# A change to a kernel

A Trainium2 kernel in Tile. Each change is traced through the code before it is run; then its result is given, and at the end why.

## The kernel

This version passes the check below. Parts that the changes do not touch are left out, as marked.

~~~python
import math
from contextlib import ExitStack
import concourse.bass as bass
import concourse.tile as tile
from concourse import mybir
from concourse.masks import make_identity
from concourse._compat import with_exitstack
F32 = mybir.dt.float32
F32R = mybir.dt.float32r
I32 = mybir.dt.int32
F16 = mybir.dt.float16
BF16 = mybir.dt.bfloat16
# ... lines 13 to 16 left out
PSUM = bass.MemoryType.PSUM
DRAM = bass.MemoryType.DRAM
B, C, L = 4, 96, 4096
HW = 64
NL = 2
DS = 16
DIN = 192
DTR = 6
TC = 512
NCH = L // TC
H = 192
NI, NJ = 128, 32
CT = C + 2
HID = 384
NHC = HID // 128
EPS = 1e-5
_V_LNG, _V_LNB = 0, 2
_V_GPB, _V_FUSB, _V_BNG, _V_BNB, _V_L1B = 4, 5, 6, 7, 8
_V_ATT = 9
_NV = _V_ATT + 2 * 8
def _load(nc, pool, src, shape, name, dtype=F32):
    t = pool.tile(shape, dtype, name=name, tag=name)
    nc.sync.dma_start(t, src)
    return t
# ... lines 41 to 70 stand in the diff
    nc.gpsimd.memset(mean1, 1.0 / C)
    sel = wp.tile([128, 4, 128], F32R, name="sel", tag="sel")
    nc.vector.tensor_copy(sel, selF)
    aneg = wp.tile([128, NL * 24], F32, name="aneg", tag="aneg")
    nc.scalar.activation(aneg, a_log, AF.Exp)
    nc.vector.tensor_scalar(aneg, aneg, -1.0, None, ALU.mult)
    p_w = ps_mm.tile([128, TC], F32, name="p_w", tag="mm")
    of_w = wp.tile([128, 2, C], F32, name="of_w", tag="of_w")
    for h in range(2):
        nc.tensor.matmul(p_w[:, h * C : (h + 1) * C], out_wT[:, h, :], fus_w, start=True, stop=True)
# ... lines 81 to 91 stand in the diff
        nc.vector.tensor_tensor(t, cw, ig[:, None, 0:DIN].to_broadcast([C + 1, 4, DIN]), ALU.mult)
        wk.append(t)
        t = wp.tile([C + 1, DIN], F32, name=f"wz{l}", tag=f"wz{l}")
        nc.vector.tensor_copy(t, ig[:, DIN:])
        wz.append(t)
    hst, hn_buf = {}, {}
    for l in range(NL):
        for pr in range(2):
            hst[pr, l] = wp.tile([128, 48], F32, name=f"hst{pr}_{l}", tag=f"hst{pr}_{l}")
            nc.gpsimd.memset(hst[pr, l], 0.0)
        for b in range(B):
            hn_buf[b, l] = wp.tile([C + 1, 3 + TC], F32, name=f"hn{b}_{l}", tag=f"hn{b}_{l}")
            nc.gpsimd.memset(hn_buf[b, l][:, 0:3], 0.0)
            nc.gpsimd.memset(hn_buf[b, l][C:, 3:], 1.0)
# ... lines 106 to 153 stand in the diff
        nc.vector.tensor_scalar(vh, ve, -0.5, None, ALU.mult)
        for _ in range(3):
            nc.gpsimd.tensor_tensor(a, r, r, ALU.mult)
# ... lines 157 to 171 stand in the diff
                    r[:, n * 4 + j : n * 4 + j + 1].to_broadcast([128, C]),
                    ident,
# ... lines 174 to 315 stand in the diff
        st = k * 16 + r * 4
        nc.scalar.copy(hst[pr, l][:, st : st + 4], hss[g][:, :, TC - 1])
    def reduce(g):
        unit, k, r, h = steps[2 * g]
        if r == 0:
            pys[unit, k] = ps_y.tile([128, TC], F32, name=f"py_{name(2 * g)}", tag="py")
        hc = hcs.pop(g)
        for i in range(4):
            nc.tensor.matmul(
                pys[unit, k][32 * i : 32 * i + 32], red[:, r, :], hc[:, i, :], start=(r == 0), stop=(r == 3)
# ... lines 326 to 406 stand in the diff
    r = pool.tile(shape, F32, name=f"{name}_r", tag="rs_r")
    nc.scalar.activation(r, ve, AF.Sqrt)
    nc.vector.reciprocal(r, r)
    a = pool.tile(shape, F32, name=f"{name}_a", tag="rs_a")
    nc.vector.tensor_tensor(a, r, r, ALU.mult)
    nc.vector.tensor_tensor(a, a, ve, ALU.mult)
    nc.vector.tensor_scalar(a, a, -0.5, 1.5, ALU.mult, ALU.add)
    nc.vector.tensor_tensor(r, r, a, ALU.mult)
    return r
_TURN = (56, 12, 41, 16, 19, 58, 70, 74, 11, 5, 77, 93, 66, 79, 22)
_QUAD = tuple((32 * u + s) % C for u in range(3) for s in (24, 11, 94, 4, 10))
_ORBITS = (
    ((1, 8), (3, 11), (6, 13)), ((3, 8), (3, 13), (8, 13)), ((0, 4), (5, 9), (10, 14)), ((0, 2), (5, 7), (10, 12)),
# ... lines 420 to 423 left out
NE = len(_EDGES)
NR = len(_TURN)
def _features(ctx, tc, io, w, fd, fstats, xstats, p2, tok):
    nc = tc.nc
    wp = ctx.enter_context(tc.tile_pool(name="nw", bufs=1))
    work = ctx.enter_context(tc.tile_pool(name="nwork", bufs=2))
    feat = ctx.enter_context(tc.tile_pool(name="nfeat", bufs=2))
    big = ctx.enter_context(tc.tile_pool(name="nbig", bufs=1))
    ps = ctx.enter_context(tc.tile_pool(name="nps", bufs=2, space=PSUM))
    ps_y = ctx.enter_context(tc.tile_pool(name="npsy", bufs=3, space=PSUM))
    ps_t = ctx.enter_context(tc.tile_pool(name="npst", bufs=2, space=PSUM))
# ... lines 435 to 438 left out
    def small(name, n=B):
        return work.tile([C, n], F32, name=name, tag=name)
    xmv = work.tile([C, B, 2], F32, name="xmv", tag="xmv")
    fmv = work.tile([C, B, 2], F32, name="fmv", tag="fmv")
    for b in range(B):
        nc.vector.bn_aggr(xmv[:, b, :], xstats[:, b])
        nc.vector.bn_aggr(fmv[:, b, :], fstats[:, b])
    p_g = ps.tile([C, B], F32, name="p_g", tag="ps")
    nc.tensor.matmul(p_g, gp_w, xmv[:, :, 0], start=True, stop=True)
    gp = small("gp")
    nc.scalar.activation(gp, p_g, AF.Relu, bias=vec[:, _V_GPB : _V_GPB + 1])
    p_c = ps.tile([C, B], F32, name="p_c", tag="ps")
    nc.tensor.matmul(p_c, fus_g, gp, start=True, stop=True)
    cb = small("cb")
    nc.vector.tensor_scalar(cb, p_c, vec[:, _V_FUSB : _V_FUSB + 1], None, ALU.add)
    mb = small("mb")
    nc.vector.tensor_tensor(mb, fmv[:, :, 0], cb, ALU.add)
    mu = small("mu", 1)
    nc.vector.tensor_reduce(mu, mb, AX.X, ALU.add)
    nc.vector.tensor_scalar(mu, mu, 1.0 / B, None, ALU.mult)
    dv = small("dv")
    nc.vector.tensor_scalar(dv, mb, mu, None, ALU.subtract)
    nc.vector.tensor_tensor(dv, dv, dv, ALU.mult)
    nc.vector.tensor_tensor(dv, dv, fmv[:, :, 1], ALU.add)
    var = small("var", 1)
    nc.vector.tensor_reduce(var, dv, AX.X, ALU.add)
    nc.vector.tensor_scalar(var, var, 1.0 / B, None, ALU.mult)
# ... lines 466 to 469 left out
    nc.vector.tensor_scalar(shf, cb, mu, scl, ALU.subtract, ALU.mult)
    nc.vector.tensor_scalar(shf, shf, vec[:, _V_BNB : _V_BNB + 1], None, ALU.add)
    wk = wp.tile([128, NE, C], F32, name="wk", tag="wk")
    bias = vec[:, _V_L1B : _V_L1B + 1]
    def weights():
        for k0 in range(0, NE, 10):
            n = min(10, NE - k0)
            ld = {}
            for m in ("bw1", "bm1", "bw2", "bm2"):
                ld[m] = work.tile([128, 10, C], F32, name=f"{m}_{k0}", tag="rows")
                nc.sync.dma_start(ld[m][:, :n, :], io[m][:, k0 : k0 + n, :])
                if m == "bm1":
                    nc.gpsimd.tensor_tensor(wk[:, k0 : k0 + n, :], ld["bw1"][:, :n], ld["bm1"][:, :n], ALU.mult)
                if m == "bm2":
                    nc.gpsimd.tensor_tensor(ld["bw2"][:, :n], ld["bw2"][:, :n], ld["bm2"][:, :n], ALU.mult)
                yield
            nc.gpsimd.tensor_tensor(wk[:, k0 : k0 + n, :], wk[:, k0 : k0 + n, :], ld["bw2"][:, :n], ALU.add)
# ... lines 487 to 490 left out
    def norms(b):
# ... lines 492 to 494 left out
        gst = work.tile([C, NCH, 6], F32, name=f"gst{b}", tag="gst")
        def fetch(ch):
            xt = work.tile([C, TC], F32, name=f"xr_{b}_{ch}", tag="xr", bufs=4)
            nc.sync.dma_start(xt, io["x"][b, :, ch * TC : (ch + 1) * TC])
            nc.sync.dma_start(f[:, ch * TC : (ch + 1) * TC], fd[b][:, ch * TC : (ch + 1) * TC])
            xts.append(xt)
        for ch in range(3):
            fetch(ch)
        yield
        for ch in range(NCH):
            fc = f[:, ch * TC : (ch + 1) * TC]
            nc.scalar.activation(fc, fc, AF.Identity, bias=shf[:, b : b + 1], scale=scl)
            if ch + 3 < NCH:
                fetch(ch + 3)
            yield
            nc.vector.tensor_tensor(fc, fc, xts[ch], ALU.add)
            yield
            nc.vector.bn_stats(gst[:, ch, :], fc)
        gmv = small(f"gmv{b}", 2)
        nc.vector.bn_aggr(gmv, gst)
        p_m = ps.tile([C, 1], F32, name=f"p_m{b}", tag="ps")
        nc.tensor.matmul(p_m, grp, gmv[:, 0:1], start=True, stop=True)
        gm = small(f"gm{b}", 1)
        nc.scalar.copy(gm, p_m)
        yield
        dd = small(f"dd{b}", 1)
        nc.vector.tensor_tensor(dd, gmv[:, 0:1], gm, ALU.subtract)
        nc.vector.scalar_tensor_tensor(dd, dd, dd, gmv[:, 1:2], ALU.mult, ALU.add)
        p_v = ps.tile([C, 1], F32, name=f"p_v{b}", tag="ps")
        nc.tensor.matmul(p_v, grp, dd, start=True, stop=True)
        yield
        gr = _rsqrt(nc, work, p_v, [C, 1], f"gn{b}")
# ... lines 527 to 530 left out
        yield
        NY = 16
        for y0 in range(0, HW, NY):
            ya, ye = y0 + 1 if y0 else 0, min(y0 + NY + 1, HW)
            nc.scalar.activation(gpad[:, ya + 1 : ye + 1, 1 : HW + 1], f3[:, ya:ye], AF.Identity, bias=gs, scale=gr)
            yield
            rows = work.tile([C, NY + 2, HW], F32, name=f"rows{b}_{y0}", tag="rows")
            g = gpad[:, y0 : y0 + NY + 2, :]
            nc.vector.tensor_tensor(rows, g[:, :, 0:HW], g[:, :, 1 : HW + 1], ALU.add)
            yield
            nc.vector.tensor_tensor(rows, rows, g[:, :, 2 : HW + 2], ALU.add)
            yield
            pt = work.tile([C, NY, HW], F32, name=f"pt{b}_{y0}", tag="pt")
            nc.vector.tensor_tensor(pt, rows[:, 0:NY, :], rows[:, 1 : NY + 1, :], ALU.add)
            yield
            nc.vector.tensor_tensor(pt, pt, rows[:, 2 : NY + 2, :], ALU.add)
# ... lines 547 to 550 left out
            yield
    def copies(b, q):
        got = []
        for r in range(NR):
            t = work.tile([128, TC], F32, name=f"cp_{b}_{q}_{r}", tag=f"cp{r}")
            cols = slice(q * TC, (q + 1) * TC)
            nc.sync.dma_start(t[0:C], p2[b][_TURN[r] : _TURN[r] + C, cols])
            nc.sync.dma_start(t[C:], p2[b][_QUAD[r] : _QUAD[r] + 32, cols])
            got.append(t)
        return got
    def to_tokens(b):
# ... lines 562 to 564 left out
        for j0 in range(0, NJ, 4):
# ... lines 566 to 568 left out
            nc.scalar.copy(tt[:, j0 : j0 + 4, 0:C], p_t)
            yield
        nc.sync.dma_start(tok[b], tt)
    def between(b):
        if b:
            yield from to_tokens(b - 1)
        if b + 1 < B:
            yield from norms(b + 1)
    with tc.manual_schedule():
        side = weights()
        for _ in norms(0):
            next(side, None)
        for _ in side:
# ... lines 582 to 584 left out
        for b in range(B):
            side = between(b)
            for q in range(NCH):
                cps, last = nxt, (b, q) == (B - 1, NCH - 1)
# ... lines 589 to 613 left out
        for _ in to_tokens(B - 1):
            pass
def _token_params(nc, wp, prep, ps, io, vec):
    ctr = _load(nc, prep, io["k_center"], [C, C], "tctr")
    prm = []
    for i in range(2):
# ... lines 620 to 641 left out
        at = _V_ATT + i * 8
# ... lines 643 to 661 left out
def _tokens(ctx, tc, io, w, prm, tok, out):
    nc = tc.nc
    wp = ctx.enter_context(tc.tile_pool(name="tw", bufs=1))
    slots = ctx.enter_context(tc.tile_pool(name="tslot", bufs=5))
    work = ctx.enter_context(tc.tile_pool(name="twork", bufs=2))
    ps_x = ctx.enter_context(tc.tile_pool(name="tpsx", bufs=3, space=PSUM))
    ps = ctx.enter_context(tc.tile_pool(name="tps", bufs=5, space=PSUM))
# ... lines 669 to 677 left out
    def slot(name, n=1):
        return slots.tile([128, SLOT], F32, name=name, tag="slot")
    def stats(u, t):
        st = work.tile([128, NJ, 6], F32, name=f"st_{u}", tag="st")
        for j in range(NJ):
            nc.vector.bn_stats(st[:, j, :], t[:, j, 0:C])
        def col(tag):
            return work.tile([128, NJ], F32, name=f"{tag}_{u}", tag=tag)
# ... lines 686 to 694 left out
    def attention(u, d, t):
# ... lines 696 to 698 left out
        for j0 in range(0, NJ, 4):
            p_t = ps.tile([C + 1, 4, 128], F32, name=f"plt_{u}_{j0}", tag="ps")
# ... lines 701 to 704 left out
            for j in range(0, 4, 2):
                p_h = ps.tile([128, 2, H], F32, name=f"ph_{u}_{j0}_{j}", tag="ps")
                for jj in range(2):
                    nc.tensor.matmul(p_h[:, jj, :], tT[:, j + jj, :], d["w1"], start=True, stop=True)
                for jj in range(2):
                    at = j0 + j + jj
# ... lines 711 to 717 left out
            p_a = ps.tile([128, 2, H], F32, name=f"pa_{u}_{j}", tag="ps")
# ... lines 719 to 722 left out
        for h in range(2):
            s = slot(f"a2{h}_{u}").rearrange("p (k h) -> p k h", h=C)
            nc.vector.transpose(s.rearrange("p k h -> p h k"), a1[:, :, h * C : (h + 1) * C].rearrange("p j h -> p h j"))
            a2.append(s)
        vs = slot(f"v_{u}").rearrange("p (k c) -> p k c", c=C)
        NM = 4
        for k0 in range(0, NJ, NM):
            zs = []
            for h in range(2):
# ... lines 732 to 734 left out
                parts = lambda a: a.rearrange("p (g n m) -> p g n m", n=2, m=32)
                px = p_x.rearrange("p k m -> p (k m)")
                x = work.tile([C, NM * 128], F32, name=f"cross_{u}_{k0}_{h}", tag="cross")
                xv, pv = parts(x), parts(px)
                nc.scalar.activation(xv[:, :, 0, :], pv[:, :, 1, :], AF.Identity, scale=d["nid"][h])
                nc.scalar.activation(xv[:, :, 1, :], pv[:, :, 0, :], AF.Identity, bias=d["ib"][h], scale=d["id"][h])
                z = work.tile([C, 2, NM * 128], F32, name=f"zz_{u}_{k0}_{h}", tag="zz", bufs=4)
                nc.vector.scalar_tensor_tensor(z[:, 0, :], px, d["rd"][h], x, ALU.mult, ALU.add)
                nc.vector.scalar_tensor_tensor(z[:, 1, :], px, d["rd"][h], x, ALU.mult, ALU.subtract)
                zr = z.rearrange("p a (g n m) -> p (a g) n m", n=2, m=32)[:, :, 0, :]
                z0, z1 = parts(z[:, 0, :]), parts(z[:, 1, :])
                nc.vector.tensor_scalar(zr, zr, d["rb"][h], 0.0, ALU.add, ALU.max)
                nc.vector.tensor_scalar(z0[:, :, 1, :], z0[:, :, 1, :], 0.0, None, ALU.max)
                nc.vector.tensor_scalar(z1[:, :, 1, :], z1[:, :, 1, :], 0.0, None, ALU.min)
                if k0 == 0:
                    nc.scalar.activation(z0[:, 0, :, 0], pv[:, 0, :, 0], AF.Relu, bias=d["rb"][h], scale=d["rd"][h])
                    nc.vector.memset(z1[:, 0, :, 0], 0.0)
                zs.append(z)
            for k in range(0, NM, 4):
                p_v = ps.tile([128, 4, C], F32, name=f"pv_{u}_{k0}_{k}", tag="ps")
                for kk in range(4):
                    cols = slice((k + kk) * 128, (k + kk + 1) * 128)
                    first = k0 + k + kk == 0
                    if first:
                        nc.tensor.matmul(p_v[:, kk, :], dc, d["sh2"], start=True, stop=False)
                    for n in range(2):
                        for h in range(2):
                            nc.tensor.matmul(
                                p_v[:, kk, :],
                                zs[h][:, n, cols],
                                d["w2"][:, h, :],
                                start=not first and n == 0 and h == 0,
                                stop=n == 1 and h == 1,
                            )
                nc.scalar.copy(vs[:, k0 + k : k0 + k + 4, :], p_v)
        gs = slot(f"g_{u}").rearrange("p (j c) -> p j c", c=C)
        for c0 in range(0, C, 16):
            p_g = ps.tile([128, NJ, 16], F32, name=f"pg_{u}_{c0}", tag="ps")
            for n, ks in ((1, slice(1, NJ)), (0, slice(0, 1))):
                nc.tensor.matmul(p_g[:, ks, :], ibd[:, n, :], vs[:, ks, c0 : c0 + 16], start=True, stop=True)
            nc.vector.transpose(gs[:, :, c0 : c0 + 16].rearrange("p j c -> p c j"), p_g.rearrange("p m c -> p c m"))
        for j0 in range(0, NJ, 4):
            p_o = ps.tile([128, 4, C], F32, name=f"poo_{u}_{j0}", tag="ps")
# ... lines 778 to 780 left out
            nc.vector.tensor_tensor(tj, p_o, tj, ALU.add)
    def ffn(u, d, t):
        m, v, r = stats(f"f{u}", t)
        q = work.tile([128, NJ, C], F8, name=f"lnq_{u}", tag="lnq", bufs=1)
        for j in range(NJ):
            nc.vector.tensor_scalar(
                q[:, j, :], t[:, j, 0:C], m[:, j : j + 1], r[:, j : j + 1], ALU.subtract, ALU.mult, saturate=False
            )
        q16 = slots.tile([128, NJ, C], BF16, name=f"q16_{u}", tag="q16", bufs=1)
        nc.scalar.copy(q16, q)
        for j0 in range(0, NJ, 4):
            p_t = ps.tile([C, 4, 128], BF16, name=f"pqt_{u}_{j0}", tag="ps")
# ... lines 793 to 797 left out
            for hc in range(NHC):
                p_f = ps.tile([128, 512], F32, name=f"pf1_{u}_{j0}_{hc}", tag="ps")
                nc.tensor.matmul(p_f, d["fw1"][:, hc * 128 : (hc + 1) * 128], qT, start=True, stop=True)
                y = work.tile([128, 512], F16, name=f"y16_{u}_{j0}_{hc}", tag="y16")
                nc.scalar.copy(y, p_f)
                nc.vector.tensor_scalar(r1[:, hc, :], y, d["fb1"][:, hc : hc + 1], 0.0, ALU.add, ALU.max)
            hq = work.tile([128, NHC, 512], F8, name=f"hq_{u}_{j0}", tag="hq")
            nc.vector.tensor_copy(hq, r1, saturate=False)
            p_o = ps.tile([128, 4, C], F32, name=f"pf2_{u}_{j0}", tag="ps")
            for j in range(4):
                for hc in range(NHC):
                    nc.tensor.matmul(
                        p_o[:, j, :], hq[:, hc, j * 128 : (j + 1) * 128], d["fw2"][:, hc, :], start=(hc == 0), stop=(hc == NHC - 1)
                    )
            o = work.tile([128, 4 * C], F16, name=f"o16_{u}_{j0}", tag="o16")
            nc.scalar.copy(o, p_o.rearrange("p j c -> p (j c)"))
            o2 = work.tile([128, 4, C], F16, name=f"o2_{u}_{j0}", tag="o2")
            nc.vector.tensor_tensor(o2.rearrange("p j c -> p (j c)"), o, d["fb2"], ALU.add)
            tj = t[:, j0 : j0 + 4, 0:C]
            nc.vector.tensor_tensor(tj, tj, o2, ALU.add)
    ts = {}
    def finish(b):
# ... lines 820 to 822 left out
        for j0 in range(0, NJ, 4):
            p_t = ps.tile([C, 4, 128], F32, name=f"pot_{b}_{j0}", tag="ps")
            for j in range(4):
                nc.tensor.transpose(p_t[:, j, :], t[:, j0 + j, 0:C], ident)
            nc.scalar.copy(ov[:, j0 : j0 + 4, :], p_t)
# ... lines 828 to 831 left out
    for b0 in range(0, B, 2):
# ... lines 833 to 835 left out
        for i in range(NL):
# ... lines 837 to 843 left out
def kernel_body(ctx: ExitStack, tc: tile.TileContext, io, out):
    nc = tc.nc
    cp = ctx.enter_context(tc.tile_pool(name="common", bufs=1))
    dp = ctx.enter_context(tc.tile_pool(name="scratch", bufs=1, space=DRAM))
    w = _shared(nc, cp, io)
    p2 = [dp.tile([2 * C, L], F32, name=f"p2_{b}", tag=f"p2_{b}") for b in range(B)]
    tok = [dp.tile([128, NJ, CT], F32, name=f"tok_{b}", tag=f"tok_{b}") for b in range(B)]
    fd = [dp.tile([C, L], F32, name=f"fd_{b}", tag=f"fd_{b}") for b in range(B)]
    with tc.tile_pool(name="stats", bufs=1) as fp:
        fstats = fp.tile([C, B, NCH, 6], F32, name="fstats", tag="fstats")
        xstats = fp.tile([C, B, NCH, 6], F32, name="xstats", tag="xstats")
        with ExitStack() as c:
            _mamba(c, tc, io, w, fd, fstats, xstats)
        with tc.tile_pool(name="tprm", bufs=1) as wp:
            with ExitStack() as c:
                prep = c.enter_context(tc.tile_pool(name="tprep", bufs=1))
                ps = c.enter_context(tc.tile_pool(name="tpps", bufs=1, space=PSUM))
                _features(c, tc, io, w, fd, fstats, xstats, p2, tok)
                prm = _token_params(nc, wp, prep, ps, io, w["vec"])
# ... lines 863 to 872 left out
def _layout(np, x):
    f = lambda a: np.ascontiguousarray(a)
    g = lambda n: np.asarray(x[n])
    io = {}
    io["x"] = f(g("x").reshape(B, C, L))
    vec = np.zeros((C, _NV), np.float32)
    vec[:, _V_LNG : _V_LNG + 2] = g("L0_conv_ln_g").T
    vec[:, _V_LNB : _V_LNB + 2] = g("L0_conv_ln_b").T
    for at, n in ((_V_GPB, "gp_b"), (_V_FUSB, "fus_b"), (_V_BNG, "bn_g"), (_V_BNB, "bn_b")):
        vec[:, at] = g("L0_conv_" + n)
    vec[:, _V_L1B] = g("L1_conv_bias")
    for i in range(2):
        p = f"L{2 + i}_attn_"
        cols = [np.diagonal(g(p + "r")), np.diagonal(g(p + "i")), g(p + "rb"), g(p + "ib")]
        for k, c in enumerate(cols):
            at = _V_ATT + i * 8 + k * 2
            vec[:, at : at + 2] = c.reshape(2, C).T
    io["vec"] = vec
    io["in_w"] = f(g("L0_conv_in_w"))
    split = lambda a, ax: [np.take(a, np.arange(128), ax), np.take(a, np.r_[128:DIN, 128:DIN], ax)]
    xw = g("L0_conv_xproj_w")
    xw = np.concatenate([xw[:, :, :DTR], np.zeros((NL, DIN, 32 - DTR), np.float32), xw[:, :, DTR:]], axis=2)
    io["xp"] = f(np.stack(split(xw, 1), axis=1))
    dw = g("L0_conv_dt_w")
    io["dt_w"] = np.zeros((NL, 128, 256), np.float32)
    for n in range(2):
# ... lines 899 to 905 stand in the diff
    io["conv_w"] = f(np.broadcast_to(g("L0_conv_conv_w").transpose(0, 2, 1)[:, None], (NL, C + 1, 4, DIN)))
    pv = [split(g("L0_conv_" + n), 1) for n in ("conv_b", "dt_b", "Dp")]
    io["pvec"] = f(np.stack([np.stack(x, axis=1) for x in pv], axis=1).transpose(3, 0, 1, 2).reshape(128, NL * 6))
    io["fus_wT"] = f(g("L0_conv_fus_w").T)
    io["gp_wT"] = f(g("L0_conv_gp_w").T)
    row = lambda r: np.r_[(_TURN[r] + np.arange(C)) % C, (_QUAD[r] + np.arange(32)) % C]
    pairs = np.stack([np.stack([row(e[0]), row(e[1])], axis=1) for e in _EDGES], axis=1)
    flat = np.sort(pairs.reshape(-1, 2), axis=1)
    _, first = np.unique(flat[:, 0] * C + flat[:, 1], return_index=True)
    assert len(first) == C * (C + 1) // 2
    once = np.zeros(len(flat), np.float32)
    once[first] = 1.0
    c, d, once = pairs[:, :, 0], pairs[:, :, 1], once.reshape(pairs.shape[:2])
# ... lines 919 to 921 left out
        io[n + "2"] = f(np.where((once * (c != d))[:, :, None] > 0, a[:, d, c].transpose(1, 2, 0), 0))
    both = lambda n: [g(f"L{2 + i}_{n}") for i in range(2)]
    io["w1T"] = np.zeros((2, C + 1, H), np.float32)
    io["w1T"][:, :C] = np.stack([a.T for a in both("attn_w1")])
    io["w2T"] = f(np.stack([a.T for a in both("attn_w2")]))
    for n, rows in (("bn1", C + 1), ("bn2", C)):
        v = np.stack([np.stack(both(f"attn_{n}_{k}")) for k in ("gamma", "beta", "mean", "var")], axis=1)
        io[n] = f(np.broadcast_to(v[:, None], (2, rows) + v.shape[1:]))
    io["fw1T"] = f(np.stack([a.T for a in both("ffn_W1")]))
    io["fw2T"] = f(np.stack([a.T for a in both("ffn_W2")]))
    io["fb1"] = f(np.stack([a.reshape(NHC, 128).T for a in both("ffn_b1")]))
    io["fb2"] = f(np.stack([np.broadcast_to(np.tile(a, 4), (128, 4 * C)) for a in both("ffn_b2")]))
# ... lines 934 to 945 stand in the diff
    grp = np.kron(np.eye(C // 3), np.full((3, 3), 1.0 / 3.0))
    k["k_group"] = grp.astype(np.float32)
    i = np.arange(NI)
    j = np.arange(NJ)
    m = np.arange(32)
    root = math.sqrt(L)
    f = np.zeros((NI, NJ, 4, 32))
    for q, k1 in ((0, m), (2, 32 + m)):
        th = 2.0 * np.pi / L * ((NJ * i[:, None, None] + j[None, :, None]) * k1 % L)
        f[:, :, q], f[:, :, q + 1] = np.cos(th), -np.sin(th)
    f[:, :, 1, 0] = (1.0 - 2.0 * (i % 2))[:, None]
    f = f.reshape(NI, NJ, 128)
# ... lines 958 to 966 left out
    zero = np.zeros((NJ, 16))
    first = np.block([[np.cos(th), zero, im0, zero], [zero, np.cos(half), zero, -np.sin(half)]])
    two = lambda a, b: np.block([[a, np.zeros((64, 64))], [np.zeros((64, 64)), b]]) / root
    k["k_bd"] = np.concatenate([two(first, whole), two(whole, whole)], axis=1)
    k["k_ibd"] = np.concatenate([two(first, whole).T, two(whole, whole).T], axis=1)
    dc = np.zeros((1, 128))
    dc[0, 0] = root
    k["k_dc"] = dc
    return {n: np.ascontiguousarray(a, np.float32) for n, a in k.items()}
def kernel(**inputs):
# ... lines 977 to 981 left out
    io = {n[3:]: nc.dram_tensor(n, a.shape, F32, kind="ExternalInput").ap() for n, a in arrays.items()}
    out = nc.dram_tensor("out", (B, C, L), F32, kind="ExternalOutput").ap()
# ... lines 984 to 986 left out
    return r.results[0]["out"].reshape(B, C, HW, HW)
~~~

## The check

Each version is built for the chip and then run in the instruction-level simulator with its race detector on. The run must end, and the outputs must be finite and agree with the reference within bounds. A version can fail by a data race, a semaphore race, a deadlock, NaN or inf, wrong values, a read of memory that it has not written, or a refusal by the build. The simulator fills memory that was never written with NaN and refuses most reads of bytes that still belong to an earlier tile. Tile gives a tile its slot at its first write; tiles of one tag take their slots in the order in which the code first writes them, while other ready work may be reordered; a deadlock over slots is found when the kernel is built.

## Change 1, to the kernel above

~~~diff
--- before.py
+++ after.py
@@ -41,30 +41,31 @@
 def _mamba(ctx, tc, io, w, fd, fstats, xstats):
     nc = tc.nc
     wp = ctx.enter_context(tc.tile_pool(name="mw", bufs=1))
-    work = ctx.enter_context(tc.tile_pool(name="mwork", bufs=2))
+    work = ctx.enter_context(tc.tile_pool(name="mwork", bufs=1))
     scan = ctx.enter_context(tc.tile_pool(name="mscan", bufs=2))
     dp = ctx.enter_context(tc.tile_pool(name="mdram", bufs=2, space=DRAM))
     ps_mm = ctx.enter_context(tc.tile_pool(name="mps", bufs=1, space=PSUM))
-    ps_dl = ctx.enter_context(tc.tile_pool(name="mpsdl", bufs=2, space=PSUM))
-    ps_du = ctx.enter_context(tc.tile_pool(name="mpsdu", bufs=1, space=PSUM))
+    ps_q = ctx.enter_context(tc.tile_pool(name="mpsq", bufs=3, space=PSUM))
     ps_y = ctx.enter_context(tc.tile_pool(name="mpsy", bufs=1, space=PSUM))
     vec, ident = w["vec"], w["ident"]
-    def stage(name, shape, tag, at, size):
+    def stage(name, shape, tag, at, size, bufs):
         n = math.prod(shape[1:])
-        t = scan.tile([128, size, TC], F32, name=name, tag=tag).rearrange("p a m -> p (a m)")[: shape[0], at : at + n]
+        t = scan.tile([128, size, TC], F32, name=name, tag=tag, bufs=bufs).rearrange("p a m -> p (a m)")
+        t = t[: shape[0], at : at + n]
         return t.rearrange("p (a m) -> p a m", a=shape[1]) if len(shape) == 3 else t
+    A, HS, HC = ("a", 0, 2, 5), ("hs", 0, 4, 2), ("hc", 0, 4, 2)
     def staged(src, name, *where):
         t = stage(name, *where)
         nc.sync.dma_start(t, src)
         return t
     pv = _load(nc, wp, io["pvec"], [128, NL * 6], "pvec")
-    a_log = staged(io["a_log"], "a_log", [128, NL * 24], "dbx", 0, 2)
+    a_log = staged(io["a_log"], "a_log", [128, NL * 24], *A)
     xp = _load(nc, wp, io["xp"].rearrange("l h c m -> c l h m"), [128, NL, 2, 64], "xp")
     dt_w = _load(nc, wp, io["dt_w"].rearrange("l r d -> r l d"), [128, NL, 256], "dt_w")
     out_w = _load(nc, wp, io["out_w"].rearrange("h c m -> c h m"), [128, 2, C], "out_w")
     fus_w = _load(nc, wp, io["fus_wT"][0:C, :], [C, C], "fus_w")
-    out_wT = staged(io["out_wT"], "out_wT", [C, 2, 128], "hc", 0, 4)
-    selF = staged(io["k_sel"].rearrange("c (j m) -> c j m", j=4), "selF", [128, 4, 128], "dbx", 0, 2)
+    out_wT = staged(io["out_wT"], "out_wT", [C, 2, 128], *HC)
+    selF = staged(io["k_sel"].rearrange("c (j m) -> c j m", j=4), "selF", [128, 4, 128], *A)
     red = _load(nc, wp, io["k_red"].rearrange("c (j m) -> c j m", j=4), [128, 4, 32], "red")
     ctr = _load(nc, wp, io["k_center"], [C, C], "ctr")
     mean1 = wp.tile([C, 1], F32, name="mean1", tag="mean1")
@@ -81,11 +82,11 @@
     nc.scalar.copy(of_w.rearrange("p h c -> p (h c)"), p_w[:, 0 : 2 * C])
     wk, wz = [], []
     for l in range(NL):
-        iw = staged(io["in_w"][l], f"iw{l}", [C, 2 * DIN], "hs", 0, 4)
-        cw = staged(io["conv_w"][l], f"cw{l}", [C + 1, 4, DIN], "hc", 0, 4)
+        iw = staged(io["in_w"][l], f"iw{l}", [C, 2 * DIN], *HS)
+        cw = staged(io["conv_w"][l], f"cw{l}", [C + 1, 4, DIN], *HC)
         p_b = ps_mm.tile([128, TC], F32, name=f"p_b{l}", tag="mm")
         nc.tensor.matmul(p_b[C : C + 1, 0 : 2 * DIN], vec[:, _V_LNB + l : _V_LNB + l + 1], iw, start=True, stop=True)
-        ig = stage(f"ig{l}", [C + 1, 2 * DIN], "dbx", 0, 2)
+        ig = stage(f"ig{l}", [C + 1, 2 * DIN], *A)
         nc.vector.tensor_scalar(ig[:C], iw, vec[:, _V_LNG + l : _V_LNG + l + 1], None, ALU.mult)
         nc.scalar.copy(ig[C:], p_b[C : C + 1, 0 : 2 * DIN])
         t = wp.tile([C + 1, 4, DIN], F32, name=f"wk{l}", tag=f"wk{l}")
@@ -106,48 +107,58 @@
     def col(l, n, k):
         at = l * 6 + n * 2 + (k == 2)
         return pv[:, at : at + 1]
-    def mm(u, shape=None):
-        return ps_mm.tile(shape or [128, TC], F32, name=f"mm_{u}", tag="mm")
+    units = []
+    for ch in range(NCH + 1):
+        units += [(ch, 0, 0)] * (ch < NCH) + [(ch - 1, 1, 1)] * (ch > 0)
+        units += [(ch, 0, 1), (ch, 1, 0)] * (ch < NCH)
+    late = [n for n, (ch, l, pr) in enumerate(units) if l and units.index((ch, 0, pr)) > n - 3]
+    steps = [(unit, k, r, h) for unit in units for k in range(3) for r in range(4) for h in range(2)]
+    NS = 24
     seq, made, ys = {}, {}, {}
-    def load(ch):
-        for b in range(B):
-            xt = work.tile([C, TC], F32, name=f"x_{b}_{ch}", tag=f"x{b}", bufs=1)
-            nc.sync.dma_start(xt, io["x"][b, :, ch * TC : (ch + 1) * TC])
-            seq[b, ch, 0] = xt
-    def front(unit):
+    pqs, das, dbs, hss, hcs, pys = {}, {}, {}, {}, {}, {}
+    def tag(unit):
+        return "_".join(map(str, unit))
+    def mm(nm, unit, shape=None):
+        return ps_mm.tile(shape or [128, TC], F32, name=f"mm_{nm}{tag(unit)}", tag="mm")
+    def tl(nm, unit, shape, dtype=F32, bufs=1, to=None):
+        return work.tile(shape, dtype, name=f"{nm}_{tag(unit)}", tag=to or nm, bufs=bufs)
+    def load(unit):
         ch, l, pr = unit
-        u = f"{ch}_{l}_{pr}"
+        if l == 0:
+            for b in (2 * pr, 2 * pr + 1):
+                xt = work.tile([C, TC], F32, name=f"x_{b}_{ch}", tag=f"x{b}")
+                nc.sync.dma_start(xt, io["x"][b, :, ch * TC : (ch + 1) * TC])
+                seq[b, ch, 0] = xt
+    def norm(unit):
+        ch, l, pr = unit
         bs = (2 * pr, 2 * pr + 1)
-        def tl(tag, shape=None, dtype=F32, bufs=None):
-            kw = {} if bufs is None else {"bufs": bufs}
-            return work.tile(shape or [128, TC], dtype, name=f"{tag}_{u}", tag=tag, **kw)
-        if l == 0 and pr == 0:
-            load(ch)
-            yield "AB"
-            yield "AB"
-        xc, sqs = {}, []
+        xc, sqs, ps = {}, {}, {}
+        def centred(n):
+            xc[n] = tl(f"xc{n}", unit, [C, TC])
+            nc.scalar.copy(xc[n], ps[n])
+            sqs[n] = tl(f"sq{n}", unit, [C, TC])
+            nc.scalar.activation(sqs[n], xc[n], AF.Square)
         for n, b in enumerate(bs):
-            p = mm(f"xc{n}{u}", [C, TC])
-            nc.tensor.matmul(p, ctr, seq[b, ch, l], start=True, stop=True)
-            xc[b] = tl(f"xc{n}", [C, TC], bufs=1)
-            nc.scalar.copy(xc[b], p)
-            sq = tl("sq", [C, TC])
-            nc.scalar.activation(sq, xc[b], AF.Square)
-            sqs.append(sq)
-            yield "AB"
+            if n:
+                centred(0)
+            ps[n] = mm(f"xc{n}", unit, [C, TC])
+            nc.tensor.matmul(ps[n], ctr, seq[b, ch, l], start=True, stop=True)
+            yield
             if l == 0:
                 nc.vector.bn_stats(xstats[:, b, ch, :], seq[b, ch, 0])
-        p_v = mm(f"v{u}", [128, 3, 8])
+        centred(1)
+        yield
+        p_v = mm("v", unit, [128, 3, 8])
         for n in range(2):
             for j in range(4):
                 nc.tensor.matmul(
                     p_v[:, 0, n * 4 + j : n * 4 + j + 1], sqs[n][:, j * 128 : (j + 1) * 128], mean1, start=True, stop=True
                 )
-        yield "AB"
+        yield
         ve, it = p_v[:, 1, :], p_v[:, 2, :].bitcast(I32)
-        r = tl("r", [128, 8])
-        vh = tl("vh", [128, 8])
-        a = tl("ra", [128, 8])
+        r = tl("r", unit, [128, 8])
+        vh = tl("vh", unit, [128, 8])
+        a = tl("ra", unit, [128, 8])
         nc.vector.tensor_scalar(ve, p_v[:, 0, :], EPS, None, ALU.add)
         nc.vector.tensor_single_scalar(it, ve.bitcast(I32), 1, op=ALU.logical_shift_right)
         nc.vector.tensor_scalar(r.bitcast(I32), it, -1.0, float(0x5F3759DF), ALU.mult, ALU.add)
@@ -157,15 +168,14 @@
             nc.gpsimd.tensor_tensor(a, a, vh, ALU.mult)
             nc.gpsimd.tensor_scalar(a, a, 1.5, None, ALU.add)
             nc.gpsimd.tensor_tensor(r, r, a, ALU.mult)
-        for n, b in enumerate(bs):
-            if ch:
+        if ch:
+            for b in bs:
                 hn = hn_buf[b, l]
                 nc.scalar.copy(hn[:, 0:3], hn[:, TC:])
-        yield "B"
-        yield "B"
-        yield "B"
+        yield
+        yield
         for n, b in enumerate(bs):
-            p = mm(f"r{n}{u}", [C, TC])
+            p = mm(f"r{n}", unit, [C, TC])
             for j in range(4):
                 nc.tensor.matmul(
                     p[:, j * 128 : (j + 1) * 128],
@@ -174,142 +184,172 @@
                     start=True,
                     stop=True,
                 )
-            yield "A"
-            nc.vector.tensor_tensor(hn_buf[b, l][:C, 3:], p, xc[b], ALU.mult)
-            yield "B" if n == 0 else "A"
-        def taps(p, weights, k, offs, fl):
-            for t, off in offs:
+            yield
+            nc.vector.tensor_tensor(hn_buf[b, l][:C, 3:], p, xc[n], ALU.mult)
+        yield
+    def front(unit):
+        ch, l, pr = unit
+        bs = (2 * pr, 2 * pr + 1)
+        for j in range(6):
+            k = j % 3
+            p = mm(f"i{j}", unit)
+            taps = [(wk[l][:, t, :], t) for t in range(4)] if j < 3 else [(wz[l], 3)]
+            for t, (wt, off) in enumerate(taps):
                 cols = slice(off, off + TC)
-                wt = weights[:, t, :] if t is not None else weights
-                f = dict(start=fl[0] and t == offs[0][0], stop=fl[1] and t == offs[-1][0])
+                f = dict(start=t == 0, stop=t + 1 == len(taps))
                 if k < 2:
                     nc.tensor.matmul(p, wt[:, 0:128], hn_buf[bs[k], l][:, cols], **f)
                 else:
                     for n in range(2):
                         nc.tensor.matmul(p[64 * n : 64 * n + 64], wt[:, 128:DIN], hn_buf[bs[n], l][:, cols], **f)
-        xcv, zs = [], []
-        for k in range(3):
-            p = mm(f"cv{k}{u}")
-            taps(p, wk[l], k, [(0, 0), (1, 1)], (True, False))
-            yield "B"
-            taps(p, wk[l], k, [(2, 2), (3, 3)], (False, True))
-            t = tl(f"xcv{k}")
-            nc.scalar.activation(t, p, AF.Silu, bias=col(l, 0, k))
-            xcv.append(t)
-            yield "A"
-        p = mm(f"dbl{u}")
+                yield
+            if j == 0:
+                xz = tl("xz", unit, [128, 6, TC], bufs=2)
+            if j < 3:
+                nc.scalar.activation(xz[:, j, :], p, AF.Identity, bias=col(l, 0, k))
+            else:
+                nc.scalar.copy(xz[:, j, :], p)
+            yield "free"
+        nc.scalar.activation(xz, xz, AF.Silu)
+        yield
+        yield
+        p = mm("dbl", unit)
         for n in range(2):
-            nc.tensor.matmul(p[64 * n : 64 * n + 64], xp[:, l, 0, :], xcv[n], start=True, stop=False)
+            nc.tensor.matmul(p[64 * n : 64 * n + 64], xp[:, l, 0, :], xz[:, n, :], start=True, stop=False)
+        yield
         for n in range(2):
             rows = slice(64 * n, 64 * n + 64)
-            nc.tensor.matmul(p[rows], xp[rows, l, 1, :], xcv[2][rows], start=False, stop=True)
-        dbl = tl("dbl")
+            nc.tensor.matmul(p[rows], xp[rows, l, 1, :], xz[rows, 2, :], start=False, stop=True)
+        yield
+        dbl = tl("dbl", unit, [128, TC])
         nc.scalar.copy(dbl, p)
         bb, cc = [], []
         for n in range(2):
-            dd = dp.tile([2, DS, TC], F32, name=f"dd{n}_{u}", tag=f"dd{n}")
+            dd = dp.tile([2, DS, TC], F32, name=f"dd{n}_{tag(unit)}", tag=f"dd{n}")
             nc.sync.dma_start(dd.rearrange("a s t -> (a s) t"), dbl[64 * n + 32 : 64 * n + 64])
             for at, nm, got in ((0, "bb", bb), (1, "cc", cc)):
-                t = tl(f"{nm}{n}")
-                nc.sync.dma_start(t, dd[at][None].to_broadcast([8, DS, TC]))
+                t = tl(f"{nm}{n}", unit, [128, TC], bufs=2)
+                nc.sync.dma_start(t, dd[at][:, None].to_broadcast([DS, 8, TC]))
                 got.append(t)
-        yield "B"
+        yield
+        dl = tl("dl", unit, [128, 3, TC])
         for k in range(3):
-            p = mm(f"z{k}{u}")
-            taps(p, wz[l], k, [(None, 3)], (True, True))
-            t = tl(f"zs{k}")
-            nc.scalar.activation(t, p, AF.Silu)
-            zs.append(t)
-            yield "B"
-        parts = []
-        for k in range(3):
-            p = mm(f"d{k}{u}")
+            p = mm(f"d{k}", unit)
             if k < 2:
                 rows = slice(64 * k, 64 * k + DTR)
                 nc.tensor.matmul(p, dt_w[rows, l, 0:128], dbl[rows], start=True, stop=True)
             else:
                 nc.tensor.matmul(p, dt_w[:, l, 128:256], dbl, start=True, stop=True)
-            dl = tl("dl")
-            _softplus(nc, tl, dl, p, col(l, 1, k))
-            yield "A"
-            dh = tl("dh", dtype=F32R, bufs=4)
-            nc.scalar.copy(dh, dl)
-            du = tl("du", bufs=1)
-            nc.gpsimd.tensor_tensor(du, dl, xcv[k], ALU.mult)
-            lo = tl("dlo", dtype=F32R, bufs=4)
-            nc.gpsimd.tensor_tensor(lo, dl, dh.bitcast(F32), ALU.subtract)
-            dr = tl("dr", bufs=1)
-            for n in range(2):
-                nc.sync.dma_start(dr[64 * n : 64 * n + 64], du[64 - 64 * n : 128 - 64 * n])
-            parts.append([dh, lo, dr])
+            yield
+            nc.scalar.activation(dl[:, k, :], p, AF.Identity, bias=col(l, 1, k))
+        _softplus(nc, work, dl)
+        dd = dp.tile([2, 32, 3, 2, TC], F32, name=f"ddl_{tag(unit)}", tag="ddl")
+        for q in range(4):
+            nc.sync.dma_start(dd[q // 2, :, :, q % 2, :], dl[32 * q : 32 * q + 32])
+        made[unit] = [xz, bb, cc, dd]
+        yield
+        us = []
+        for k in range(3):
+            du = tl(f"du{k}", unit, [128, TC], to="du", bufs=2)
+            nc.gpsimd.tensor_tensor(du, dl[:, k, :], xz[:, k, :], ALU.mult)
+            if k < 2:
+                ddu = dp.tile([32, TC], F32, name=f"ddu{k}_{tag(unit)}", tag=f"ddu{k}")
+                nc.sync.dma_start(ddu, du[96:128])
+                us.append([ddu])
+            else:
+                us.append([None])
             if k:
-                split_u(parts[k - 1], tl)
-            yield "B"
-        yield "A"
-        split_u(parts[2], tl)
-        made[unit] = (xcv, zs, bb, cc, parts)
-    def split_u(part, tl):
-        dr = part.pop()
-        uh = tl("uh", dtype=F32R, bufs=4)
-        nc.scalar.copy(uh, dr)
-        ul = tl("ulo", dtype=F32R, bufs=4)
-        nc.gpsimd.tensor_tensor(ul, dr, uh.bitcast(F32), ALU.subtract)
-        part += [uh, ul]
+                split(us[k - 1], last, k - 1, unit)
+            last = du
+            yield
+        split(us[2], last, 2, unit)
+        made[unit].append(us)
+        yield
+    def split(u, du, k, unit):
+        uh = tl(f"uh{k}", unit, [128, TC], F32R, to="uh", bufs=4)
+        nc.scalar.copy(uh, du)
+        ul = tl(f"ul{k}", unit, [128, TC], F32R, to="ulo", bufs=4)
+        nc.gpsimd.tensor_tensor(ul, du, uh.bitcast(F32), ALU.subtract)
+        u += [uh, ul]
     def tail(unit):
         ch, l, pr = unit
-        u = f"{ch}_{l}_{pr}"
         cols = slice(ch * TC, (ch + 1) * TC)
         for n in range(2):
             b = 2 * pr + n
             rows = slice(64 * n, 64 * n + 64)
-            ow = out_w if l + 1 < NL else of_w
-            p = mm(f"o{n}{u}", [C, TC])
+            ow = of_w if l + 1 == NL else out_w
+            p = mm(f"o{n}", unit, [C, TC])
             nc.tensor.matmul(p, ow[:, 0, :], ys[unit, n], start=True, stop=False)
+            yield
             nc.tensor.matmul(p, ow[rows, 1, :], ys[unit, 2][rows], start=False, stop=l + 1 < NL)
+            yield
             if l + 1 < NL:
-                yield "AB"
-                s = work.tile([C, TC], F32, name=f"s_{u}_{n}", tag=f"s{b}", bufs=1)
+                s = work.tile([C, TC], F32, name=f"s_{tag(unit)}_{n}", tag=f"s{b}")
                 nc.vector.tensor_tensor(s, p, seq[b, ch, l], ALU.add)
                 seq[b, ch, l + 1] = s
+                yield "free"
             else:
                 nc.tensor.matmul(p, fus_w, seq[b, ch, l], start=False, stop=True)
-                ft = work.tile([C, TC], F32, name=f"ft_{u}_{n}", tag="ft", bufs=1)
+                yield
+                ft = work.tile([C, TC], F32, name=f"ft_{tag(unit)}_{n}", tag="ft")
                 nc.scalar.copy(ft, p)
                 nc.sync.dma_start(fd[b][:, cols], ft)
-                yield "AB"
+                yield "free"
                 nc.vector.bn_stats(fstats[:, b, ch, :], ft)
-            yield "AB"
-    units = [(ch, l, pr) for ch in range(NCH) for l in range(NL) for pr in range(2)]
-    steps = [(unit, k, r, h) for unit in units for k in range(3) for r in range(4) for h in range(2)]
-    NS = 24
-    pd, hss, hcs, pys = {}, {}, {}, {}
     def name(s):
+        unit, k, r, h = steps[s]
+        return f"{tag(unit)}_{k}_{r}_{h}"
+    def apart(s):
+        return steps[s][1] < 2 and steps[s][3] == 1
+    def acol(s, i):
         (ch, l, pr), k, r, h = steps[s]
-        return f"{ch}_{l}_{pr}_{k}_{r}_{h}"
-    def broadcasts(s):
+        g = 4 * (2 * h + i) + r
+        g = l * 24 + (g if k < 2 else 16 + g % 8)
+        return aneg[:, g : g + 1]
+    def copies(s):
         unit, k, r, h = steps[s]
-        dh, dlo, uh, ulo = made[unit][4][k]
-        p_dl = ps_dl.tile([128, 2, TC], F32, name=f"pdl_{name(s)}", tag="pdl")
-        p_du = ps_du.tile([128, 2, TC], F32, name=f"pdu_{name(s)}", tag="pdu")
+        das[s] = scan.tile([128, 2, TC], F32, name=f"a_{name(s)}", tag="a", bufs=5)
+        src = made[unit][3][h, 8 * r : 8 * r + 8, k].rearrange("c i t -> c (i t)")
+        nc.sync.dma_start(das[s].rearrange("p i t -> p (i t)"), src[None].to_broadcast([DS, 8, 2 * TC]))
+        if apart(s):
+            dbs[s] = scan.tile([128, TC], F32, name=f"db_{name(s)}", tag="db", bufs=3)
+            nc.sync.dma_start(dbs[s], made[unit][4][k][0][8 * r : 8 * r + 8][None].to_broadcast([DS, 8, TC]))
+    def ahead(s):
+        unit, k, r, h = steps[s]
+        pq = ps_q.tile([128, 2, TC], F32, name=f"pq_{name(s)}", tag="pq")
+        pqs[s] = pq
+        one = apart(s)
         for first in (True, False):
-            for p, src, turn in ((p_dl, dh if first else dlo, 0), (p_du, uh if first else ulo, 2)):
-                for i in (0, 1):
-                    q = (2 * h + i + turn) % 4
-                    rows = slice(32 * q, 32 * q + 32)
-                    nc.tensor.matmul(p[:, i, :], sel[rows, r, :], src[rows], start=first, stop=not first)
-        pd[s] = (p_dl, p_du)
-    def exps(s):
-        (ch, l, pr), k, r, h = steps[s]
-        p_dl = pd[s][0]
+            for i in (0,) if one else (0, 1):
+                q = 2 * h + i
+                rows = slice(32 * q, 32 * q + 32)
+                src = made[unit][4][k][1 if first else 2]
+                nc.tensor.matmul(pq[:, i, :], sel[rows, r, :], src[rows], start=first, stop=not first)
         for i in (0, 1):
-            g = 4 * (2 * h + i) + r
-            ga = l * 24 + (g if k < 2 else 16 + g % 8)
-            nc.scalar.activation(p_dl[:, i, :], p_dl[:, i, :], AF.Exp, scale=aneg[:, ga : ga + 1])
-    def scan1(s, i, dbx):
-        (ch, l, pr), k, r, h = steps[s]
-        st = k * 16 + r * 4 + 2 * h + i
-        nc.vector.tensor_tensor_scan(
-            hss[s // 2][:, 2 * h + i, :], pd[s][0][:, i, :], dbx[:, i, :], hst[pr, l][:, st : st + 1], ALU.mult, ALU.add
+            to = pq if one and i else das[s]
+            nc.scalar.activation(to[:, i, :], das[s][:, i, :], AF.Exp, scale=acol(s, i))
+        if one:
+            nc.gpsimd.tensor_tensor(dbs[s], dbs[s], made[unit][1][k], ALU.mult)
+    def scans(s):
+        unit, k, r, h = steps[s]
+        (ch, l, pr), g = unit, s // 2
+        if h == 0:
+            hss[g] = scan.tile([128, 4, TC], F32, name=f"hs_{name(s)}", tag="hs")
+            hcs[g] = scan.tile([128, 4, TC], F32, name=f"hc_{name(s)}", tag="hc")
+        pq, a = pqs.pop(s), das.pop(s)
+        bb, cc = made[unit][1:3]
+        at = k if k < 2 else h
+        n = 1 if apart(s) else 2
+        nc.vector.tensor_tensor(pq[:, 0:n, :], pq[:, 0:n, :], bb[at][:, None, :].to_broadcast([128, n, TC]), ALU.mult)
+        for i in (0, 1):
+            st = k * 16 + r * 4 + 2 * h + i
+            d0, d1 = (pq[:, 1, :], dbs.pop(s)) if i == n else (a[:, i, :], pq[:, i, :])
+            nc.vector.tensor_tensor_scan(
+                hss[g][:, 2 * h + i, :], d0, d1, hst[pr, l][:, st : st + 1], ALU.mult, ALU.add
+            )
+        sl = slice(2 * h, 2 * h + 2)
+        nc.gpsimd.tensor_tensor(
+            hcs[g][:, sl, :], hss[g][:, sl, :], cc[at][:, None, :].to_broadcast([128, 2, TC]), ALU.mult
         )
     def states(g):
         (ch, l, pr), k, r, h = steps[2 * g]
@@ -326,81 +366,79 @@
             )
     def gate(g):
         unit, k, r, h = steps[2 * g]
-        xcv, zs = made[unit][0:2]
-        y = work.tile([128, TC], F32, name=f"y{k}_{name(2 * g)}", tag=f"y{k}", bufs=1)
-        nc.vector.scalar_tensor_tensor(y, xcv[k], col(unit[1], 2, k), pys.pop((unit, k)), ALU.mult, ALU.add)
-        nc.gpsimd.tensor_tensor(y, y, zs[k], ALU.mult)
+        xz = made[unit][0]
+        y = work.tile([128, TC], F32, name=f"y{k}_{name(2 * g)}", tag=f"y{k}")
+        nc.vector.scalar_tensor_tensor(y, xz[:, k, :], col(unit[1], 2, k), pys.pop((unit, k)), ALU.mult, ALU.add)
+        nc.gpsimd.tensor_tensor(y, y, xz[:, 3 + k, :], ALU.mult)
         ys[unit, k] = y
     class Side:
         def __init__(self):
-            self.work = []
-        def add(self, gen):
-            self.work.append([gen, "AB"])
-        def slot(self, kind):
-            if self.work and kind in self.work[0][1]:
-                ask = next(self.work[0][0], None)
-                if ask is None:
-                    self.work.pop(0)
+            self.now, self.aside, self.at, self.turn = [], [], None, False
+        def slot(self):
+            while self.now or self.aside:
+                if self.at is None:
+                    self.turn = not self.turn
+                    self.at = self.aside if self.aside and (self.turn or not self.now) else self.now
+                got = next(self.at[0], self)
+                if got is self:
+                    self.at.pop(0)
+                if got is None:
+                    return
+                self.at = None
+        def drain(self):
+            while self.now or self.aside:
+                self.slot()
+    side = Side()
+    n_steps = len(steps)
+    with tc.manual_schedule():
+        for n in (0, 1):
+            load(units[n])
+        side.now = [norm(units[0]), front(units[0])]
+        side.drain()
+        for s in range(4):
+            copies(s)
+        for s in range(2):
+            ahead(s)
+        for s in range(n_steps + NS):
+            n, at = divmod(s, NS)
+            live = s < n_steps
+            if not live and at > 3 and not (side.now or side.aside):
+                break
+            if at == 0:
+                if n + 1 < len(units) and n + 1 not in late:
+                    side.now += ([norm(units[n + 1])] if n == 0 else []) + [front(units[n + 1])]
+            if at in (12, 14) and n + 2 < len(units) and n + 2 not in late:
+                if at == 12:
+                    load(units[n + 2])
                 else:
-                    self.work[0][1] = ask
-        def drain(self):
-            for gen, _ in self.work:
-                for _ in gen:
-                    pass
-            self.work = []
-    side = Side()
-    with tc.manual_schedule():
-        side.add(front(units[0]))
-        side.drain()
-        broadcasts(0)
-        exps(0)
-        for s in range(len(steps) + NS):
-            n, at = divmod(s, NS)
-            live = s < len(steps)
-            if not live and not side.work and at > 6:
-                break
+                    side.now.append(norm(units[n + 2]))
+            if at == 3 and n:
+                if n + 1 in late:
+                    side.now = [tail(units[n - 1]), norm(units[n + 1]), front(units[n + 1])] + side.now
+                else:
+                    side.aside.append(tail(units[n - 1]))
             if live:
-                unit, k, r, h = steps[s]
-                bb, cc = made[unit][2:4]
-                dbx = scan.tile([128, 2, TC], F32, name=f"dbx_{name(s)}", tag="dbx")
-                bsrc = bb[k] if k < 2 else bb[h]
-                nc.vector.tensor_tensor(dbx, pd[s][1], bsrc[:, None, :].to_broadcast([128, 2, TC]), ALU.mult)
-            if s % 2 == 0 and 0 < s <= len(steps):
+                scans(s)
+            if s + 2 < n_steps:
+                while len(made[steps[s + 2][0]]) < 5:
+                    side.slot()
+                ahead(s + 2)
+            if live and s + 4 < n_steps:
+                while len(made.get(steps[s + 4][0], ())) < (5 if apart(s + 4) else 4):
+                    side.slot()
+                copies(s + 4)
+            if s % 2 == 0 and 0 < s <= n_steps:
                 states(s // 2 - 1)
-            if at == 0 and n + 1 < len(units) and units[n + 1][1] == 0:
-                side.add(front(units[n + 1]))
-            if at == 4:
-                if n:
-                    side.work.insert(0, [tail(units[n - 1]), "AB"])
-                if n + 1 < len(units) and units[n + 1][1]:
-                    side.add(front(units[n + 1]))
+            if s % 2 == 1 and 2 < s <= n_steps + 1:
+                reduce(s // 2 - 1)
+            if s % 8 == 2 and 2 < s <= n_steps + 2:
+                gate(s // 2 - 2)
+            side.slot()
+            side.slot()
             if at == NS - 1:
                 side.drain()
-            side.slot("A")
-            if s + 1 < len(steps):
-                broadcasts(s + 1)
-            if live:
-                if h == 0:
-                    hss[s // 2] = scan.tile([128, 4, TC], F32, name=f"hs_{name(s)}", tag="hs")
-                scan1(s, 0, dbx)
-            if s + 1 < len(steps):
-                exps(s + 1)
-            if live:
-                scan1(s, 1, dbx)
-                if h == 0:
-                    hcs[s // 2] = scan.tile([128, 4, TC], F32, name=f"hc_{name(s)}", tag="hc")
-                csrc = cc[k] if k < 2 else cc[h]
-                sl = slice(2 * h, 2 * h + 2)
-                nc.gpsimd.tensor_tensor(
-                    hcs[s // 2][:, sl, :], hss[s // 2][:, sl, :], csrc[:, None, :].to_broadcast([128, 2, TC]), ALU.mult
-                )
-            side.slot("B")
-            if s % 2 == 0 and 0 < s <= len(steps):
-                reduce(s // 2 - 1)
-            if s % 8 == 1 and 8 < s <= len(steps) + 1:
-                gate(s // 2 - 1)
-def _softplus(nc, tl, out, p, bias):
-    nc.scalar.activation(out, p, AF.Softplus, bias=bias)
+def _softplus(nc, pool, t):
+    nc.scalar.activation(t, t, AF.Softplus)
 def _rsqrt(nc, pool, var, shape, name):
     ve = pool.tile(shape, F32, name=f"{name}_ve", tag="rs_ve")
     nc.vector.tensor_scalar(ve, var, EPS, None, ALU.add)
@@ -899,7 +937,7 @@
         io["dt_w"][:, 64 * n : 64 * n + DTR, 0:128] = dw[:, :, :128]
         io["dt_w"][:, 64 * n : 64 * n + DTR, 128 + 64 * n : 192 + 64 * n] = dw[:, :, 128:]
     al = g("L0_conv_A_log").reshape(NL, 24, 8, DS)
-    io["a_log"] = f(al.transpose(2, 3, 0, 1).reshape(128, NL * 24))
+    io["a_log"] = f(al.transpose(3, 2, 0, 1).reshape(128, NL * 24))
     ow = g("L0_conv_out_w")
     io["out_w"] = f(np.stack(split(ow[0], 0)))
     io["out_wT"] = f(np.stack(split(ow[1].T, 1), axis=1))
@@ -934,12 +972,12 @@
     return io
 def _constants(np):
     k = {}
-    sel = np.zeros((4, 32, 4, 8, DS), np.float32)
-    red = np.zeros((8, DS, 4, 32), np.float32)
+    sel = np.zeros((4, 32, 4, DS, 8), np.float32)
+    red = np.zeros((DS, 8, 4, 32), np.float32)
     for j in range(4):
         for d in range(8):
-            sel[:, 8 * j + d, j, d, :] = 1.0
-            red[d, :, j, 8 * j + d] = 1.0
+            sel[:, 8 * j + d, j, :, d] = 1.0
+            red[:, d, j, 8 * j + d] = 1.0
     k["k_sel"] = sel.reshape(128, 4 * 128)
     k["k_red"] = red.reshape(128, 4 * 32)
     k["k_center"] = np.eye(C) - 1.0 / C
~~~

### Trace

1. Hunks in order.
 - Pools: `work` default bufs becomes 1; PSUM is `mps` 1, `mpsq` 3, `mpsy` 1. `stage` gains bufs; staging moves to tags `a` (5), `hs`, `hc`.
 - `units` is reordered, with a `late` list. `load` and `norm` are split from `front`.
 - `xz` joins conv and z outputs. `dl` goes to DRAM tile `ddl`, and a quarter of du to `ddu`.
 - `copies`/`ahead`/`scans` replace broadcasts/exps/scan1, and `Side` gets two lists with "free" points.
 - Constants and `a_log` turn the partition layout from (channel, state) to (state, channel).

2. PSUM. `pq` is [128,2,512] fp32 = 4 KiB = 2 banks, times 3 = 6. `mm` is 1 and `py` is 1: 8 of 8 banks. It fits exactly.

3. SBUF per partition.
 - work: x 8K, xc/sq 8K, xz 24K, dbl 2K, bb/cc 16K, dl 6K, du 4K, uh 8K, ulo 8K, s 8K, ft 2K, y 6K = 100K.
 - scan: a 20K, hs 16K, hc 16K, db 6K = 58K.
 - `mw`: hn about 16K, wk 6K, the rest about 10K. Stats add 1.5K.
 - The sum is near 192K against about 208K usable (the Trainium skill's SBUF size page). `_shared` is left out; the printed names (`vec`, `ident`) are small.

4. Layout. Is every partition p = 8*state + channel?
 - `al.transpose(3, 2, 0, 1)` gives (DS, 8, NL, 24).
 - `sel[:, 8*j+d, j, :, d]` and `red[:, d, j, 8*j+d]` match it.
 - `dd[at][:, None].to_broadcast([DS, 8, TC])` puts state s on rows 8s..8s+7.
 - `src[None].to_broadcast([DS, 8, 2*TC])` repeats the 8 channels per state. All five agree.

5. Channels. `dd[q // 2, :, :, q % 2, :]` takes `dl[32q:32q+32]` as [32,3,TC]. The reader `[h, 8r:8r+8, k]` is [8,2,TC] with steps TC and 1, so (i t) merges, and i is quadrant q=2h+i. The old code swapped halves through `dr` and undid that with `turn` 2. Both are gone, and `q = 2*h + i` reads du directly. For apart steps (k<2, h=1), i=1 is q=3, rows 96..127, exactly `du[96:128]`. `acol` keeps the old g formula. For k=2, h picks batch h in `bb[at]`, as rows 0-63 are batch 0. Correct.

6. Operands in `scans`. Ordinary step: n=2, d0 from SBUF `a`, d1 from PSUM `pq`. Apart: n=1; i=0 as before; i=1 takes `pq[:, 1, :]` (Exp written by ACT in fp32) and `dbs`, already multiplied by bb on GpSimd in SBUF. Each Vector instruction has one PSUM tensor input, and GpSimd has none. In `ahead`, row tile 2h writes bank i=0 and row tile 2h+1 bank i=1. Within one `pq` tile two row tiles never share a bank, and start/stop pairs stay per bank.

7. Order of units: (0,0,0),(0,0,1),(0,1,0),(1,0,0),(0,1,1),(1,0,1),(1,1,0),(2,0,0)... For n=2, index 0 > -1, so it is late. For n=4, 1 > 1 is false; n=6, 3 > 3 is false. `late` = [2].

8. Does `side.now = [...]` lose a list held in `side.at`? It runs only at n=1, at=3. By the end of n=0 the last generator was popped and `at` set to None, and nothing was added at n=1, at=0. The new list holds tail 0, norm 2, front 2, in the order that `seq` needs.

9. The single `mm` slot. Generators switch only at "free" or at their end. Before each "free" in `front` the ACT read of p is issued; in `tail`, the add or copy is. `norm` has no "free", and `centred(0)` reads p before the second p is written. So no interleaved generator finds an unread p.

10. `xz` has 2 bufs. Front(n+1) starts at at=0. Its four tap yields use slots 1-4; slot 5, in at=2, first writes `xz`. The old holder n-1 is last read by its k=2 gate, at s%8==2, so at=2. In that iteration `gate(...)` stands before `side.slot()`. The margin is one line, and it holds.

11. `uh` and `ulo` have 4 bufs, 3 tiles a unit. Tile (n+1, k=2) takes the slot of (n, k=1), last read by ahead(step 15), issued at at=13. Counting front yields: 12 + 3 for the projections, 2 after Silu, 2 dbl, 1, 3 for dt, 1, then 4; split 2 runs about slot 28. A layer-0 tail adds 4, giving slot 32, at=15. A layer-1 tail adds 6. At n=0 norm(1) adds 9; n=1 starts at 3. None comes before at=13.

12. `y` has 1 buf. y0(n) is written at at=10; its old reader is tail(n-1)'s first matmul. The tail joins at at=3 and front's free points are at slots 5, 9 and 13, so either parity starts it by slot 13, at=6. Its second half follows by about slot 17, before y1 at at=18. `s` for layer 1 is therefore written by about slot 18, before norm(n+2) is queued at at=14, so `seq` has its key.

13. `x{b}` has 1 buf. load(units[3]) comes at n=1, at=12; tail 0, the last reader of x for b=0,1, begins at at=3. Unit 5 loads at n=3, and tail 1 ran in n=2. `s0` of chunk 1 is written by tail 3 at n=4, after tail 2 read the old one at n=3.

14. Scan buffers. `a`: `copies(s+4)` follows `scans(s)`, at most 5 live even without it. `db`: 3 suffices. `pq`: `ahead(s+2)` leaves two live. `py`: the gate at s=10 precedes reduce(4) at s=11. `hc`(g) is read at s=2g+3, before `hc`(g+2) at 2g+4.

15. Forced loops. At at=20 `copies` needs length 4; at=21 is apart and needs 5; at=22 `ahead` needs 5. Front(n+1) is always in the list, so the `while` ends. Unit 2 needs 41 slots from at=3 and is finished by these loops.

16. The end. At n=32, at=2 the last gate runs, at=3 adds the last tail, and the loop breaks only after at>3 with both lists empty. du2 is first written after split 0 was issued, so `du` with 2 bufs holds. `hst` is updated by `states` well before the same (pr, l) returns, three or more units later.

17. Weighing. No fault was found. The riskiest accesses are the `xz` reuse, closed by `gate(s // 2 - 2)` standing before `side.slot()`, and the `uh` reuse, closed by `ahead(s + 2)` at at=13 against slot 32. What remains is an unseen builder rule or a miscounted slot. The forecast is a pass.

Verdict before the run: it passes the check (chance of passing: 84 in 100).

### Result

The version passed the check. It also gave the right result on a Trainium2 chip.

## Why change 1 passed

A near version deadlocked:

~~~text
DeadlockException: Deadlock detected!
Tile mm_o00_0_1_1640 (needed by I-1641, InstMatmult from kernel.py::281) is waiting for a slot of tag 'mm' of pool 'mps' (bufs=1); all of that tag's slots are held by mm_i11_0_0_1618.
Tile a_0_1_0_1_1_1_1715 (needed by I-1716, InstDMACopy from kernel.py::312) is waiting for a slot of tag 'a' of pool 'mscan' (bufs=5); all of that tag's slots are held by a_0_1_0_0_3_0_1610, a_0_1_0_0_3_1_1631, a_0_1_0_1_0_0_1656, a_0_1_0_1_0_1_1674, a_0_1_0_1_1_0_1698.
If the tiles on a line above must be live at the same time, raise bufs= for their tag or give some of them another tag.
  line 1016, in kernel: with tile.TileContext(nc) as tc:
~~~

From that version to this one:

~~~diff
--- before.py
+++ after.py
@@ -210,4 +210,5 @@
             else:
                 nc.scalar.copy(xz[:, j, :], p)
+            yield "free"
         nc.scalar.activation(xz, xz, AF.Silu)
         yield
@@ -287,4 +288,5 @@
                 nc.vector.tensor_tensor(s, p, seq[b, ch, l], ALU.add)
                 seq[b, ch, l + 1] = s
+                yield "free"
             else:
                 nc.tensor.matmul(p, fus_w, seq[b, ch, l], start=False, stop=True)
@@ -293,7 +295,6 @@
                 nc.scalar.copy(ft, p)
                 nc.sync.dma_start(fd[b][:, cols], ft)
-                yield
+                yield "free"
                 nc.vector.bn_stats(fstats[:, b, ch, :], ft)
-        yield
     def name(s):
         unit, k, r, h = steps[s]
@@ -373,14 +374,19 @@
     class Side:
         def __init__(self):
-            self.now, self.aside = [], []
-        def slot(self, aside=False):
-            for q in ((self.aside, self.now) if aside else (self.now, self.aside)):
-                while q:
-                    if next(q[0], self) is not self:
-                        return
-                    q.pop(0)
+            self.now, self.aside, self.at, self.turn = [], [], None, False
+        def slot(self):
+            while self.now or self.aside:
+                if self.at is None:
+                    self.turn = not self.turn
+                    self.at = self.aside if self.aside and (self.turn or not self.now) else self.now
+                got = next(self.at[0], self)
+                if got is self:
+                    self.at.pop(0)
+                if got is None:
+                    return
+                self.at = None
         def drain(self):
             while self.now or self.aside:
-                self.slot(True)
+                self.slot()
     side = Side()
     n_steps = len(steps)
@@ -428,5 +434,5 @@
             if s % 8 == 2 and 2 < s <= n_steps + 2:
                 gate(s // 2 - 2)
-            side.slot(at % 2 == 1)
+            side.slot()
             side.slot()
             if at == NS - 1:
~~~

PSUM is full: `pq` takes six banks, `mm` and `py` one each. All side work therefore shares one `mm` slot, while `tail` and the next `front` alternate.

A projection in `front` holds `p` across yields between its taps. In `tail`, `p` is likewise held between the `ow` matmuls. If the other generator runs there, its first matmul needs a slot whose release lies later in the written order.

What prevents this is the place of `self.at = None`, the only line that lets `slot` choose a list again. It is reached only when a generator ends or yields "free"; a plain yield meets `if got is None: return`, and the same generator resumes. Each "free" stands after the read of `p` has been issued: `nc.scalar.activation(xz[:, j, :], p, ...)` or `nc.scalar.copy` in `front`, the add or the copy to `ft` in `tail`. `norm` never yields "free".

The near version chose a queue on every call with `side.slot(at % 2 == 1)`. Its message shows the result: `mm_o00_0_1` (tail of unit 0_0_1) waits while `mm_i11_0_0` (projection 1 of unit 1_0_0) holds the slot, likely parked between taps. The second line, tag `a`, is likely a consequence: its holders await work queued behind the stuck matmul. The deciding rule comes from the code and the message: with one slot under a manual schedule, the holder's accesses on the engine of the next tile's first write must be written before that write.

The trace in hindsight. Step 9 decided it, naming the very switch points that the near version lacked.

Steps 7 and 8 are false. Step 7 says "`late` = [2]". There are 32 units; unit 31 is (7, 1, 1) and (7, 0, 1) has index 29, and 29 > 28, so `late` is [2, 31]. Step 8's "It runs only at n=1, at=3" is then false too: the list is also replaced at n=30, at=3. The same reasoning covers that case: the drain ended n=29, nothing was added at n=30, at=0, and tail 29 precedes norm 31.

The counts for `xz`, `uh`, `y` and `a` recount correctly. Step 3 rested partly on the left-out `_shared`; the pass settles that the space fits. Step 17's doubt about a miscounted slot is settled as well.

To carry over. When generators that share a one-slot PSUM tag are interleaved under a manual schedule, check at every switch point that the last read of the held tile has already been issued. Evaluate a computed exception list such as `late` at the end of the sequence as well as at its start.
